# A change to a kernel

A Trainium2 kernel in raw Bass. Each change is traced through the code before it is run; then its result is given, and at the end why.

## The inputs

From the reference program:

~~~python
kernel_name = 'mk_xattn_seq_d2_seqx_r4_9bab84'
~~~

The reference program's inputs, by name, type and shape:

~~~text
x: float32 [8, 256, 256]
ctx_768: float32 [8, 77, 192]
mask_BxS2_if1: int32 [8, 77]
L0_xattn_ln1_g: float32 [4, 256]
L0_xattn_ln1_b: float32 [4, 256]
L0_xattn_w_qkv: float32 [4, 256, 3072]
L0_xattn_w_sa_o: float32 [4, 1024, 256]
L0_xattn_b_sa_o: float32 [4, 256]
L0_xattn_ln2_g: float32 [4, 256]
L0_xattn_ln2_b: float32 [4, 256]
L0_xattn_w_q: float32 [4, 256, 1024]
L0_xattn_w_kv: float32 [4, 192, 2048]
L0_xattn_w_ca_o: float32 [4, 1024, 256]
L0_xattn_b_ca_o: float32 [4, 256]
L0_xattn_ln3_g: float32 [4, 256]
L0_xattn_ln3_b: float32 [4, 256]
L0_xattn_w_ff1: float32 [4, 256, 1024]
L0_xattn_b_ff1: float32 [4, 1024]
L0_xattn_w_ff2: float32 [4, 1024, 256]
L0_xattn_b_ff2: float32 [4, 256]
L1_xattn_Wq: float32 [256, 2048]
L1_xattn_Wk: float32 [192, 2048]
L1_xattn_Wv: float32 [192, 2048]
L1_xattn_Wo: float32 [2048, 256]
L1_xattn_gamma: float32 [256]
L1_xattn_beta: float32 [256]
~~~

## The kernel

This version passes the check below. Parts that the changes do not touch are left out, as marked.

~~~python
from contextlib import ExitStack
import concourse.bass as bass
from concourse import mybir
F32 = mybir.dt.float32
F32R = mybir.dt.float32r
I32 = mybir.dt.int32
ALU = mybir.AluOpType
ACT = mybir.ActivationFunctionType
AX = mybir.AxisListType
P = 128
L = 4
B = 8
S = 256
C = 256
H = 16
D = 64
KC = 77
KP = 78
HF = 8
EPS = 1e-5
SCALE = D ** -0.5
SCALE_F = 256 ** -0.5
NPAIR = H // 2
CH = 1024
NA_LOW, NB, NC, NA_HIGH = 4, 8, 4, 4
PER_LAYER = NA_LOW + NB + NC + NA_HIGH
NSTREAM = NA_HIGH + L * PER_LAYER
NCHUNK = NSTREAM + 12
CW = (B + 1) * KP
QK_USES = 1 + NPAIR * B
LAYER_USES = 2 * QK_USES + B + 1
# ... lines 32 to 38 left out
LAYER_VUSES = 2 + A_VUSES * B + 1 + B_VUSES * B
O_AT = 0
QK_AT = [4 * CH, 5 * CH, 6 * CH, 2 * CH]
V_AT = [7 * CH, 7 * CH + 512, 3 * CH, 3 * CH + 512]
LOW_ORDER = [0, 3, 2, 1]
def build(nc, x, ctx_t, mask, wts, par, rows, rows_f, out):
    with ExitStack() as ctx:
        def sb(name, shape, dt=F32):
            return ctx.enter_context(nc.sbuf_tensor(name, shape, dt))
        def sem(name):
            return ctx.enter_context(nc.semaphore(name))
        w0h, w0l = sb("w0h", [P, 8 * CH], F32R), sb("w0l", [P, 8 * CH], F32R)
        w1h, w1l = sb("w1h", [P, 8 * CH], F32R), sb("w1l", [P, 8 * CH], F32R)
        staged = sb("staged", [P, CH])
        xres = sb("xres", [P, B + 1, 2, C])
# ... lines 54 to 62 stand in the diff
        oth, otl = sb("oth", [P, 2, S], F32R), sb("otl", [P, 2, S], F32R)
        cTh, cTl = sb("cTh", [P, 2, CW], F32R), sb("cTl", [P, 2, CW], F32R)
        brow = sb("brow", [P, 3, C])
        pk = sb("pk", [P, 20])
        ident = sb("ident", [P, P])
        stats = sb("stats", [P, 2, 6])
        mv = sb("mv", [P, 2, 2])
        vare = sb("vare", [P, 2])
        rstd = sb("rstd", [P, 2])
        half = sb("half", [P, 2])
        ones = sb("ones", [P, 1])
        eps = sb("eps", [P, 1])
        pace = sb("pace", [P, 1])
        nmax = sb("nmax", [P, 2, 4])
        nbias = sb("nbias", [P, 2, 4])
        psums = sb("psums", [P, 2, 4])
        rsum = sb("rsum", [P, 2, 4])
        sc = [ctx.enter_context(nc.psum_tensor(f"sc{i}", [P, 512], F32)) for i in range(2)]
        pt = [ctx.enter_context(nc.psum_tensor(f"pt{i}", [P, 512], F32)) for i in range(2)]
        pv = [ctx.enter_context(nc.psum_tensor(f"pv{i}", [P, 512], F32)) for i in range(2)]
        pj = ctx.enter_context(nc.psum_tensor("pj", [P, 512], F32))
        po = ctx.enter_context(nc.psum_tensor("po", [P, 512], F32))
        def f(ap):
            return ap.bitcast(F32)
# ... lines 87 to 89 left out
        w_hi = sem("w_hi")
        w_lo = sem("w_lo")
        setup_g = sem("setup_g")
        setup_v = sem("setup_v")
        met = sem("met")
        ln_st = sem("ln_st")
        ln_mv = sem("ln_mv")
        ln_ve = sem("ln_ve")
        ln_rs = sem("ln_rs")
# ... lines 99 to 109 left out
        ctx_b = sem("ctx_b")
# ... lines 111 to 148 left out
        f_ms = sem("f_ms")
        f_mb0 = sem("f_mb0")
        f_ab = sem("f_ab")
        f_ah = sem("f_ah")
        f_al = sem("f_al")
        f_sc = sem("f_sc")
        f_mb = sem("f_mb")
        f_mx = sem("f_mx")
        f_nb = sem("f_nb")
        f_ex = sem("f_ex")
        f_rc = sem("f_rc")
        f_nm = sem("f_nm")
        f_tp = sem("f_tp")
        f_ph = sem("f_ph")
        f_pl = sem("f_pl")
        f_op = sem("f_op")
        f_xr = sem("f_xr")
        f_xc = sem("f_xc")
        f_tt = sem("f_tt")
        f_th = sem("f_th")
        f_tl = sem("f_tl")
        f_st = sem("f_st")
# ... lines 171 to 177 stand in the diff
            eng.wait_ge(met, 4 * k)
        def mm3(pe, o, w, m, start, stop, lint=False):
            (wh, wl), (mh, ml) = w, m
            pe.matmul(o, wh, mh, start=start, stop=False, skip_group_check=lint)
            pe.matmul(o, wh, ml, start=False, stop=False, skip_group_check=lint)
            return pe.matmul(o, wl, mh, start=False, stop=stop, skip_group_check=lint)
        def cols(pair, a, b):
            return pair[0][:, a:b], pair[1][:, a:b]
        W0, W1 = (w0h, w0l), (w1h, w1l)
        class At:
            def __init__(self, eng, l, b, ln_stage):
                keep = (lambda v: v if isinstance(v, int) else eng.snap(v))
                self.b = b
                self.t = keep(l * B + b)
                self.heads = keep(self.t * H)
                self.pairs = keep(self.t * NPAIR)
                base, each = ((1, NPAIR), (QK_USES + 1, NPAIR), (2 * QK_USES + 1, 1))[ln_stage]
                self.uses = keep(l * LAYER_USES + b * each + base)
# ... lines 196 to 199 left out
                if ln_stage == 1:
                    self.pairs2 = keep(self.t * H)
                    self.vuses = keep(l * LAYER_VUSES + 2 + A_VUSES * B + b * B_VUSES + 1)
                    self.contexts = keep(l * (B + 1) + b)
        def xs(b):
            if isinstance(b, int):
                return xres[:, b, :, :]
            return xres[:, bass.ds(b, 1), :, :].rearrange("p o q c -> p (o q) c")
        def ln_stats(dve, b, n):
            for q in range(2):
                last = dve.bn_stats(stats[:, q, :], xs(b)[:, q, :])
            last.then_inc(ln_st, 1)
            dve.wait_ge(ln_st, n + 1)
            dve.memset(pace[:, :], 0.0)
            for q in range(2):
                last = dve.bn_aggr(mv[:, q, :], stats[:, q, :])
            last.then_inc(ln_mv, 1)
        def ln_rstd(pool, n):
            pool.wait_ge(ln_mv, n + 1)
            pool.tensor_tensor(vare[:, :], mv[:, :, 1], eps[:, :].to_broadcast([P, 2]), ALU.add).then_inc(ln_ve, 1)
            pool.wait_ge(ln_ve, n + 1)
            pool.tensor_tensor(rstd[:, :], vare[:, :], half[:, :], ALU.pow).then_inc(ln_rs, 1)
        def ln_apply(dve, b, n):
            dve.wait_ge(ln_rs, n + 1)
            dve.wait_ge(ln_hT, n + GIVEN)
# ... lines 225 to 228 left out
        def ln_turn(pe, use, n, bank=pj, full=pj_full, free=pj_free):
            pe.wait_ge(ln_nm, n + 1)
            pe.wait_ge(free, use - 1 + GIVEN)
# ... lines 232 to 243 left out
        def ln_hi(act, use, free=pj_free, hi=pj_hi):
            act.wait_ge(free, use + GIVEN)
            act.activation(hTh[:, :, :], htr[:, :, :], ACT.Copy).then_inc(hi, 1)
        def ln_lo(dve, use, hi=pj_hi):
            dve.wait_ge(hi, use)
            dve.tensor_tensor(hTl[:, :, :], htr[:, :, :], f(hTh[:, :, :]), ALU.subtract).then_inc(ln_hT, 1)
        def split_chunk(pool, reg, dst, k):
            pool.wait_ge(stg_in, k * 16)
            if isinstance(dst, int):
                hi, lo = reg[0][:, dst:dst + CH], reg[1][:, dst:dst + CH]
            else:
                hi, lo = reg[0][:, bass.ds(dst, CH)], reg[1][:, bass.ds(dst, CH)]
            pool.tensor_tensor(hi, staged[:, :], ones[:, :].to_broadcast([P, CH]), ALU.mult).then_inc(w_hi, 2)
            pool.wait_ge(w_hi, 2 * k)
            pool.tensor_tensor(lo, staged[:, :], f(hi), ALU.subtract).then_inc(w_lo, 1)
        def split_half(pool, reg, dst, before, i):
            n, half_ = before + i // 2, i % 2
            if half_ == 0:
                pool.wait_ge(stg_in, (n + 1) * 16)
            src = staged[:, half_ * 512:(half_ + 1) * 512]
            if isinstance(dst, int):
                hi, lo = (w[:, dst + half_ * 512:dst + half_ * 512 + 512] for w in reg)
            else:
                hi, lo = (w[:, bass.ds(dst + half_ * 512, 512)] for w in reg)
            pool.tensor_tensor(hi, src, ones[:, :].to_broadcast([P, 512]), ALU.mult).then_inc(w_hi, 1)
            pool.wait_ge(w_hi, n * 2 + half_ + 1)
            last = pool.tensor_tensor(lo, src, f(hi), ALU.subtract)
            if half_:
                last.then_inc(w_lo, 1)
        def a_qk_pe(pe, i, use, ln):
            pe.wait_ge(pj_free, use - 1 + GIVEN)
            pe.wait_ge(ln_hT, ln + GIVEN)
            at = QK_AT[i // 2] + (i % 2) * 512
# ... lines 277 to 282 left out
        def a_qk_act(act, i, use):
            act.wait_ge(pj_full, use)
            act.activation(qkh[:, i % 2, :], pj[:, :], ACT.Copy).then_inc(pj_hi, 1)
        def a_qk_dve(dve, i, use):
            dve.wait_ge(pj_hi, use)
            dve.tensor_tensor(qkl[:, i % 2, :], pj[:, :], f(qkh[:, i % 2, :]), ALU.subtract).then_inc(pj_free, 1)
        vb = pv[1]
        def a_v_pe(pe, v, use, ln):
            i, tile = v
            pe.wait_ge(v_free, use - 1 + GIVEN)
            pe.wait_ge(ln_hT, ln + GIVEN)
# ... lines 294 to 307 left out
        def a_v_act(act, v, use):
            hi, lo, src = v_parts(v)
            act.wait_ge(v_full, use)
            act.activation(hi, src, ACT.Copy).then_inc(v_hi, 1)
        def a_v_dve(dve, v, use):
            hi, lo, src = v_parts(v)
            dve.wait_ge(v_hi, use)
            dve.tensor_tensor(lo, src, f(hi), ALU.subtract).then_inc(v_free, 1)
        def a_slot_pe(pe, a, h, mode):
# ... lines 317 to 328 left out
            if new:
                p, j = h // 2, h % 2
                pe.wait_ge(pj_free, a.uses + p + GIVEN)
# ... lines 332 to 340 left out
            if old(3) and (new or h - 3 < 0):
                hh = (h - 3) % H
                m = hh % 2
                pe.wait_ge(a_pl, N(3))
                pe.wait_ge(v_free, a.vuses + A_V_DONE[hh // 4] - (A_VUSES if h < 3 else 0) + GIVEN)
# ... lines 346 to 371 left out
        def a_slot_act(act, a, h, mode):
            new, old = mode != "tail", (lambda k: h - k >= 0 or mode != "first")
            N = lambda k: a.heads + (h - k) + 1
            if old(2) and (new or h - 2 < 0):
# ... lines 376 to 379 left out
                act.activation(pth[:, m, :], pt[m][:, :], ACT.Copy).then_inc(a_ph, 1)
            if old(3) and (new or h - 3 < 0):
# ... lines 382 to 385 left out
                src, dst = (slice(D, P), slice(0, D)) if j == 0 else (slice(0, D), slice(D, P))
                act.activation(part[dst, :], pv[0][src, 0:S], ACT.Copy).then_inc(a_pc, 1)
            if new:
# ... lines 389 to 392 left out
                for q in range(2):
                    last = act.activation(prob[:, m, q * S:(q + 1) * S], sc[m][:, q * S:(q + 1) * S], ACT.Exp,
                                          bias=nbias[:, m, q:q + 1], scale=SCALE,
                                          accum_out=psums[:, m, q:q + 1])
# ... lines 397 to 407 left out
        def a_slot_dve(dve, a, h, mode, b):
# ... lines 409 to 411 left out
            if old(1) and (new or h - 1 < 0):
                n = (h - 1) % 2
                dve.wait_ge(a_ex, N(1))
                dve.reciprocal(rsum[:, n, 0:2], psums[:, n, 0:2]).then_inc(a_rc, 1)
# ... lines 416 to 425 left out
            if new:
                dve.wait_ge(a_sc, N(0))
                dve.tensor_reduce(nmax[:, m, 0:2], sc[m][:, :].rearrange("p (q k) -> p q k", q=2), AX.X, ALU.max,
                                  negate=True).then_inc(a_mx, 1)
# ... lines 430 to 438 left out
            if old(3) and (new or h - 3 < 0):
                hh = (h - 3) % H
# ... lines 441 to 445 left out
                dve.tensor_tensor(otr[r, p % 2, :], pv[0][r, 0:S], part[r, :], ALU.add).then_inc(a_ot, 1)
# ... lines 447 to 455 left out
        def add_bias(pool, b, st):
            bias = brow[:, st:st + 1, :].to_broadcast([P, 2, C])
            pool.tensor_tensor(xs(b), xs(b), bias, ALU.add).then_inc(xb, 1)
# ... lines 459 to 465 left out
        def a_slot_pool(pool, a, h, mode, b, l):
            new, old = mode != "tail", (lambda k: h - k >= 0 or mode != "first")
            N = lambda k: a.heads + (h - k) + 1
            if old(1) and (new or h - 1 < 0):
                v = prob[:, (h - 1) % 2, :].rearrange("p (q k) -> p q k", q=2)
                pool.wait_ge(a_rc, N(1))
                pool.tensor_tensor(v, v, rsum[:, (h - 1) % 2, 0:2].unsqueeze(2).to_broadcast([P, 2, S]),
                                   ALU.mult).then_inc(a_nm, 1)
# ... lines 474 to 493 left out
        cbh = qkh[:, :, S:S + KP]
        cbl = qkl[:, :, S:S + KP]
        def b_qk_pe(pe, i, use, ln, ctx_b):
            pe.wait_ge(pj_free, use - 1 + GIVEN)
            pe.wait_ge(ln_hT, ln + GIVEN)
# ... lines 499 to 523 left out
        def b_v_pe(pe, i, use):
            pe.wait_ge(v_free, use - 1 + GIVEN)
# ... lines 526 to 530 left out
        def b_v_act(act, i, use):
            act.wait_ge(v_full, use)
            act.activation(vhl[0:KC, i % 2, 0, :, 0:D], vb[0:KC, 0:256].rearrange("p (h d) -> p h d", h=4),
                           ACT.Copy).then_inc(v_hi, 1)
        def b_v_dve(dve, i, use):
            dve.wait_ge(v_hi, use)
            dve.tensor_tensor(vhl[0:KC, i % 2, 0, :, D:2 * D],
                              vb[0:KC, 0:256].rearrange("p (h d) -> p h d", h=4),
                              f(vhl[0:KC, i % 2, 0, :, 0:D]), ALU.subtract).then_inc(v_free, 1)
        def b_slot_pe(pe, a, p, mode, b):
# ... lines 541 to 552 left out
            if new:
                m = p % 2
                pe.wait_ge(pj_free, a.uses + p + GIVEN)
# ... lines 556 to 564 left out
            if old(3) and (new or p - 3 < 0):
# ... lines 566 to 568 left out
                pe.wait_ge(v_free, a.vuses + B_V_OF[pp // 2] - (B_VUSES if p < 3 else 0) + GIVEN)
# ... lines 570 to 577 left out
            if new and p % 2 == 0:
                if p == 0:
                    pe.wait_ge(ctx_b, a.contexts + 1)
# ... lines 581 to 594 left out
        def b_slot_act(act, a, p, mode):
            new, old = mode != "tail", (lambda k: p - k >= 0 or mode != "first")
            N = lambda k: a.pairs + (p - k) + 1
            if old(2) and (new or p - 2 < 0):
# ... lines 599 to 602 left out
                act.activation(pth[0:KC, m, :], pt[m][0:KC, :], ACT.Copy).then_inc(b_ph, 1)
            if new:
# ... lines 605 to 608 left out
                for k in range(4):
                    q, j = k // 2, k % 2
                    last = act.activation(prob[:, m, k * KC:(k + 1) * KC],
                                          sc[m][:, q * 2 * KP + j * KP:q * 2 * KP + j * KP + KC], ACT.Exp,
                                          bias=nbias[:, m, k:k + 1], scale=SCALE,
                                          accum_out=psums[:, m, k:k + 1])
# ... lines 615 to 620 left out
            if old(3) and (new or p - 3 < 0):
# ... lines 622 to 624 left out
                for j in range(2):
                    src, dst = (slice(D, P), slice(0, D)) if j == 0 else (slice(0, D), slice(D, P))
# ... lines 627 to 632 left out
        def b_slot_dve(dve, a, p, mode, b):
# ... lines 634 to 636 left out
            if old(1) and (new or p - 1 < 0):
                n = (p - 1) % 2
                dve.wait_ge(b_ex, N(1))
                dve.reciprocal(rsum[:, n, :], psums[:, n, :]).then_inc(b_rc, 1)
# ... lines 641 to 650 left out
            if new:
                dve.wait_ge(b_sc, N(0))
                dve.tensor_reduce(nmax[:, m, :], sc[m][:, 0:4 * KP].rearrange("p (g k) -> p g k", g=4)[:, :, 0:KC],
                                  AX.X, ALU.max, negate=True).then_inc(b_mx, 1)
                dve.wait_ge(b_mx, N(0))
                dve.tensor_scalar(nbias[:, m, :], nmax[:, m, :], SCALE, None, ALU.mult).then_inc(b_nb, 1)
# ... lines 657 to 674 left out
        def context_to_fixed(dve, b, free, value):
            dve.wait_ge(free, value)
            for src, dst in ((cTh, cbh), (cTl, cbl)):
                last = dve.tensor_copy(dst, f(src[:, :, b * KP:(b + 1) * KP]) if isinstance(b, int)
                                       else f(src[:, :, bass.ds(b * KP, KP)]))
            last.then_inc(ctx_b, 1)
# ... lines 681 to 703 left out
        f1 = [sc[0], sc[1], pt[0], pt[1]]
        def c_slot_pe(pe, a, m, mode):
# ... lines 706 to 721 left out
            if new:
                pe.wait_ge(ln_hT, a.lns + 1 + GIVEN)
# ... lines 724 to 761 left out
        def c_slot_pool(pool, a, m, mode, b):
            N = lambda k: a.pairs + (m - k) + 1
            if m == 2:
                ln_rstd(pool, a.lns + 1)
            pool.wait_ge(c_gh, N(0))
            pool.tensor_tensor(g_lo[m % 4], g_raw[m % 4], f(g_hi[m % 4]), ALU.subtract).then_inc(c_gw, 1)
# ... lines 768 to 770 left out
        def run(eng, stage, l, bar, pre, slot, slots, tails):
            def at(b):
                return At(eng, l, b, stage)
            a = at(0)
            pre(a)
            for i in range(slots):
                slot(a, i, "first", 0)
            with eng.Fori(1, B) as b:
                a = at(b)
                for i in range(slots):
                    slot(a, i, "steady", b)
            a = at(B)
            for i in range(tails):
                slot(a, i, "tail", B)
            barrier(eng, bar)
        ctx_raw0 = prob[:, :, :].rearrange("p m n -> p (m n)")[:, 0:CW]
        ctx_raw1 = brow[:, :, :].rearrange("p m n -> p (m n)")[:, 0:CW]
        KOH, PAIRC = 312, 4 * KC
        END = 3 * L
        G_COLS = HF * KOH
# ... lines 791 to 833 stand in the diff
                if u >= 4:
                    pe.wait_ge(f_al, u - 3)
                for e in range(2):
                    for dc in range(2):
                        w = h * 512 + dc * 256
                        last = mm3(pe, f1[u % 4][:, e * 256:(e + 1) * 256],
# ... lines 840 to 1050 stand in the diff
            sp.sem_inc(out_done, 16)
            sp.dma_start(xres[:, 0:B, :, :], x.rearrange("b (q p) c -> p b q c", p=P)).then_inc(x_in, 16)
            for e, raw in enumerate((ctx_raw0, ctx_raw1)):
                sp.dma_start(raw, ctx_t[e, :, :]).then_inc(ctx_in, 16)
            sp.dma_start(staged[:, :], wts[0, :, :]).then_inc(stg_in, 16)
            with sp.Fori(1, NSTREAM) as k:
                sp.wait_ge(w_lo, k)
                sp.dma_start(staged[:, :], wts[bass.ds(k, 1), :, :].rearrange("o p n -> p (o n)"))\
                    .then_inc(stg_in, 16)
            final_sync(sp)
        def layers(eng, body):
            with eng.Fori(0, L) as l:
                body(l)
        @block.tensor
        def _(pe):
            pe.wait_ge(setup_g, 4)
            pe.wait_ge(w_lo, NA_HIGH)
            def body(l):
# ... lines 1069 to 1072 left out
                def a_slot(a, h, mode, b):
                    if mode == "first":
                        need = {7: 2, 10: 3, 15: 4}
                        if h in need:
                            pe.wait_ge(w_lo, l * PER_LAYER + NA_HIGH + need[h])
# ... lines 1078 to 1088 left out
        def _(act):
            def params(l):
                act.dma_start(pk[:, :], par[bass.ds(l, 1), :, :].rearrange("o p n -> p (o n)"))\
                    .then_inc(par_in, 16)
                act.dma_start(brow[:, :, :], rows[bass.ds(l, 1), :, :].rearrange("o r c -> (o r c)")
# ... lines 1094 to 1099 left out
                    ln_hi(act, a.vuses - 1, v_free, v_hi)
                    a_qk_act(act, 0, a.uses)
                    a_v_act(act, A_V[15], a.vuses)
                run(act, 0, l, 3 * l + 1, pre_a, lambda a, h, mode, b: a_slot_act(act, a, h, mode), H, 3)
                def pre_b(a):
                    ln_hi(act, a.vuses, v_free, v_hi)
                    act.wait_ge(zeroed, l + 1)
                    b_qk_act(act, 0, a.uses)
                run(act, 1, l, 3 * l + 2, pre_b, lambda a, p, mode, b: b_slot_act(act, a, p, mode), NPAIR, 3)
                run(act, 2, l, 3 * l + 3, lambda a: ln_hi(act, a.uses),
                    lambda a, m, mode, b: c_slot_act(act, a, m, mode), 8, 0)
            layers(act, body)
            final_act(act)
        @block.vector
        def _(dve):
# ... lines 1115 to 1122 stand in the diff
            dve.memset(eps[:, :], EPS).then_inc(setup_v, 1)
            dve.wait_ge(x_in, 16)
            dve.wait_ge(setup_v, 4)
            def body(l):
                def pre_a(a):
                    ln_stats(dve, 0, a.lns)
                    ln_apply(dve, 0, a.lns)
                    dve.wait_ge(par_in, (l + 1) * 32)
                    ln_raw(dve, 0, a.vuses - 1, vb, v_full, v_free)
                    ln_lo(dve, a.vuses - 1, v_hi)
                    a_qk_dve(dve, 0, a.uses)
                run(dve, 0, l, 3 * l + 1, pre_a,
                    lambda a, h, mode, b: a_slot_dve(dve, a, h, mode, b), H, 7)
                def pre_b(a):
                    dve.memset(f(vhl[:, :, 1, :, :]), 0.0).then_inc(zeroed, 1)
                    ln_stats(dve, 0, a.lns)
                    context_to_fixed(dve, 0, setup_g, 4)
# ... lines 1140 to 1155 left out
        def _(pool):
            pool.memset(ident[:, :], 0.0).then_inc(setup_g, 1)
            pool.wait_ge(setup_g, 1)
            pool.affine_select(out=ident[:, :], in_=ident[:, :], compare_op=ALU.not_equal, fill=1.0, base=0,
# ... lines 1160 to 1250 left out
~~~

## The check

Each version is built for the chip and then run in the instruction-level simulator with its race detector on. The run must end, and the outputs must be finite and agree with the reference within bounds. A version can fail by a data race, a semaphore race, a deadlock, NaN or inf, wrong values, a read of memory that it has not written, or a refusal by the build. The simulator fills memory that was never written with NaN and refuses most reads of bytes that still belong to an earlier tile.

## Change 1, to the kernel above

~~~diff
--- before.py
+++ after.py
@@ -54,9 +54,11 @@
         norm = sb("norm", [P, 2, C])
         htr = norm
         hTh, hTl = sb("hTh", [P, 2, S], F32R), sb("hTl", [P, 2, S], F32R)
+        prob = sb("prob", [P, 2, 512])
+        with nc.sbuf_tensor("landed", [P, 6 * CH], F32) as landed:
+            pass
         qkh, qkl = sb("qkh", [P, 2, 512], F32R), sb("qkl", [P, 2, 512], F32R)
         vhl = sb("vhl", [P, 2, 2, 4, 128], F32R)
-        prob = sb("prob", [P, 2, 512])
         pth, ptl = sb("pth", [P, 2, 512], F32R), sb("ptl", [P, 2, 512], F32R)
         part = sb("part", [P, S])
         otr = sb("otr", [P, 2, S])
@@ -171,7 +173,10 @@
         f_xn = sem("f_xn")
         f_y = sem("f_y")
         out_done = sem("out_done")
-        f_in = [sem(f"f_in{i}") for i in range(2)]
+        f_in = [sem(f"f_in{i}") for i in range(8)]
+        fv_ab = sem("fv_ab")
+        fv_ah = sem("fv_ah")
+        fv_al = sem("fv_al")
         GIVEN = 1
         def barrier(eng, k):
             eng.drain().then_inc(met, 1)
@@ -791,43 +796,75 @@
         VO_AT = 2 * G_COLS
         MB = brow[:, :, :].rearrange("p m n -> p (m n)")[:, 0:B * KC]
         GB = xres[:, B, :, :]
-        stage2 = [staged[:, :], prob[:, :, :].rearrange("p m n -> p (m n)")]
         yout = otr
+        landing = [*(landed[:, i * CH:(i + 1) * CH] for i in range(4)), staged[:, :],
+                   prob[:, :, :].rearrange("p m n -> p (m n)"),
+                   *(landed[:, i * CH:(i + 1) * CH] for i in range(4, 6))]
+        NLAND = len(landing)
+        FINAL_ORDER = ([("w", 0), ("w", 1), ("u", 0), ("u", 1), ("w", 2), ("u", 2), ("u", 3), ("w", 3), ("u", 4),
+                        ("u", 5), ("w", 4), ("w", 5), ("u", 6), ("u", 7), ("w", 6), ("w", 7), ("u", 8), ("u", 9),
+                        ("w", 8), ("w", 9), ("u", 10), ("u", 11), ("w", 10), ("w", 11)]
+                       + [("u", u) for u in range(12, 16)])
+        def span(a, n):
+            return slice(a, a + n) if isinstance(a, int) else bass.ds(a, n)
         def final_sync(sp):
             for i in range(12):
-                k = NSTREAM + i
-                if i < 2:
+                if i == 0:
+                    sp.wait_ge(met, 4 * (END - 1))
+                if i == 4:
+                    sp.wait_ge(w_lo, NSTREAM)
+                if i == 5:
                     sp.wait_ge(met, 4 * END)
-                else:
-                    sp.wait_ge(w_lo, k - 1)
-                sp.dma_start(stage2[i % 2], wts[k, :, :]).then_inc(f_in[i % 2], 16)
-            sp.wait_ge(w_lo, NCHUNK)
+                if i >= NLAND:
+                    sp.wait_ge(w_lo, NSTREAM + i - NLAND + 1)
+                sp.dma_start(landing[i % NLAND], wts[NSTREAM + i, :, :]).then_inc(f_in[i % NLAND], 16)
             sp.dma_start(staged[:, 0:B * KC].bitcast(I32), mask.rearrange("b k -> (b k)").partition_broadcast(P))\
                 .then_inc(f_ms, 16)
             sp.dma_start(GB, rows_f.rearrange("r c -> (r c)").partition_broadcast(P)
                          .rearrange("p (r c) -> p r c", r=2)).then_inc(f_ms, 16)
-            def store(b):
+            with sp.Fori(0, B) as b:
                 sp.wait_ge(f_y, b + 1)
-                o = out.rearrange("b (q p) c -> b p q c", p=P)
-                o = o[b] if isinstance(b, int) else o[bass.ds(b, 1), :, :, :].rearrange("o p q c -> p (o q) c")
-                sp.dma_start(o, yout[:, :, :]).then_inc(out_done, 16)
-            with sp.Fori(0, B) as b:
-                store(b)
+                sp.dma_start(out[bass.ds(b, 1), :, :].rearrange("o (q p) c -> p (o q) c", p=P), yout[:, :, :])\
+                    .then_inc(out_done, 16)
             sp.wait_ge(out_done, 16 * B + 16)
-        def unit_evac_act(act, u, n, dst, part_=P):
-            m = u[1]
-            act.wait_ge(f_ab, u[0] + 1)
-            act.activation(dst[0], f1[m][0:part_, 0:n], ACT.Copy).then_inc(f_ah, 1)
-        def unit_evac_dve(dve, u, n, dst, part_=P):
-            m = u[1]
-            dve.wait_ge(f_ah, u[0] + 1)
-            dve.tensor_tensor(dst[1], f1[m][0:part_, 0:n], f(dst[0]), ALU.subtract).then_inc(f_al, 1)
-        def g_dst(h, c):
+        def unit_evac_act(act, u, n, dst):
+            act.wait_ge(f_ab, u + 1)
+            act.activation(dst[0], f1[u % 4][:, 0:n], ACT.Copy).then_inc(f_ah, 1)
+        def unit_evac_dve(dve, u, n, dst):
+            dve.wait_ge(f_ah, u + 1)
+            dve.tensor_tensor(dst[1], f1[u % 4][:, 0:n], f(dst[0]), ALU.subtract).then_inc(f_al, 1)
+        def product_dst(u):
+            base = 4096 * (u // 8) + (u % 8) * 512
+            return cols(W1, base, base + 512)
+        def chunk_dst(i):
+            j = (i - 4) // 2
+            at = i * CH if i < 4 else (j * CH if i % 2 == 0 else 4096 + j * CH)
+            return cols(W0, at, at + CH)
+        def g_dst(i):
+            h, c = i // 2, i % 2
             return cols(W0, c * G_COLS + h * KOH, c * G_COLS + (h + 1) * KOH)
         def vo_dst(i):
             return [w[0:KC, VO_AT + i * 512:VO_AT + (i + 1) * 512] for w in W0]
-        HALF_UNITS = 16 + 4 * 4
+        def halves(eng, before, slot):
+            for hb in range(2):
+                before(hb)
+                for k in range(4):
+                    slot(4 * hb, 0, k, "first")
+                with eng.Fori(1, 4) as b4:
+                    t = eng.snap(b4 + hb * 4)
+                    for k in range(4):
+                        slot(t, b4, k, "steady")
+                for k in range(4):
+                    slot(4 * hb + 4, 4, k, "tail")
         def final_pe(pe):
+            def turn(t):
+                pe.wait_ge(f_xc, t + 1)
+                for c in range(2):
+                    for q in range(2):
+                        last = pe.transpose(pj[:, c * S + q * P:c * S + (q + 1) * P],
+                                            norm[:, q, c * P:(c + 1) * P], ident[:, :])
+                last.then_inc(f_tt, 1)
+            turn(0)
             for u in range(16):
                 h, second = u % 8, u // 8
                 pe.wait_ge(w_lo, NSTREAM + (4 + 2 * (h // 2) + 2 if second else h // 2 + 1))
@@ -840,211 +877,226 @@
                                    cols(W0, w + e * P, w + (e + 1) * P), cols(W0, 4096 + w, 4096 + w + 256),
                                    dc == 0, dc == 1)
                 last.then_inc(f_ab, 1)
-            def half_(hb):
-                base = 16 + HALF_UNITS * hb
+            def before(hb):
+                if hb:
+                    pe.wait_ge(f_mb, 16)
+                    pe.wait_ge(f_pl, 16)
                 for i in range(16):
+                    u = 16 + 16 * hb + i
                     h, c = i // 2, i % 2
-                    pe.wait_ge(f_al, base + i - 3)
-                    if i == 0:
-                        pe.wait_ge(f_al, base)
+                    pe.wait_ge(f_al, u - 3)
+                    if u == 16:
+                        pe.wait_ge(f_al, 16)
                     for e in range(2):
                         w = (h * 2 + e) * 256 + c * P
-                        last = mm3(pe, f1[i % 4][:, 0:KOH], cols(W1, w, w + P),
-                                   (ctxh(cTh, e, hb), ctxh(cTl, e, hb)), e == 0, e == 1)
+                        last = mm3(pe, f1[u % 4][:, 0:KOH], cols(W1, w, w + P),
+                                   (cTh[:, e, hb * KOH:(hb + 1) * KOH], cTl[:, e, hb * KOH:(hb + 1) * KOH]),
+                                   e == 0, e == 1)
                     last.then_inc(f_ab, 1)
-                with pe.Fori(0, 4) as b4:
-                    batch(hb, b4)
-            def ctxh(t, e, hb):
-                return t[:, e, hb * KOH:(hb + 1) * KOH]
-            def batch(hb, b4):
-                t = pe.snap(b4 + hb * 4)
-                u0 = pe.snap(t * 4 + 16 + 16 * (hb + 1))
-                n4 = pe.snap(t * 4)
-                pe.wait_ge(f_xc, t + 1)
-                for c in range(2):
-                    for q in range(2):
-                        last = pe.transpose(pj[:, c * S + q * P:c * S + (q + 1) * P],
-                                            norm[:, q, c * P:(c + 1) * P], ident[:, :])
-                last.then_inc(f_tt, 1)
-                pe.wait_ge(ctx_b, t + L * (B + 1) + 1)
-                pe.wait_ge(f_al, u0)
-                for i in range(4):
+                pe.wait_ge(f_al, 32 + 16 * hb)
+            def slot(t, b4, k, mode):
+                new, old = mode != "tail", (lambda j: k - j >= 0 or mode != "first")
+                N = lambda j: t * 4 + (k - j) + 1
+                if new:
+                    if k == 0:
+                        pe.wait_ge(f_tl, t + 1)
+                    if old(2):
+                        pe.wait_ge(f_mb, N(2))
+                    q, hh, m = k % 2, k // 2, k % 2
+                    for c in range(2):
+                        g = [w[:, c * G_COLS + hh * 4 * KOH:c * G_COLS + (hh + 1) * 4 * KOH]
+                             .rearrange("p (h n) -> p h n", h=4)[:, :, span(b4 * KP, KP)] for w in W0]
+                        last = mm3(pe, sc[m][:, 0:KOH],
+                                   (hTh[:, c, q * P:(q + 1) * P], hTl[:, c, q * P:(q + 1) * P]), g,
+                                   c == 0, c == 1)
+                    last.then_inc(f_sc, 1)
+                if old(1) and (new or k < 1):
+                    m = (k - 1) % 2
+                    pe.wait_ge(f_nm, N(1))
+                    if old(3):
+                        pe.wait_ge(f_pl, N(3))
+                    for h in range(4):
+                        last = pe.transpose(pt[m][0:KC, h * P:(h + 1) * P],
+                                            prob[:, m, h * KC:(h + 1) * KC], ident[:, :])
+                    last.then_inc(f_tp, 1)
+                if new:
+                    if k == 0:
+                        pe.wait_ge(ctx_b, t + L * (B + 1) + 1)
+                    if old(2):
+                        pe.wait_ge(fv_al, N(2))
                     for e in range(2):
-                        m = [w[:, 4096 + i * 1024:4096 + (i + 1) * 1024].rearrange("p (h e c) -> p h e c", h=2, e=2)
+                        m = [w[:, 4096 + k * 1024:4096 + (k + 1) * 1024].rearrange("p (h e c) -> p h e c", h=2, e=2)
                              [:, :, e, :] for w in W1]
-                        last = mm3(pe, f1[i][0:KC, :], (cbh[:, e, 0:KC], cbl[:, e, 0:KC]), m, e == 0, e == 1)
-                    last.then_inc(f_ab, 1)
-                pe.wait_ge(f_al, u0 + 4)
-                pe.wait_ge(f_tl, t + 1)
-                for k in range(6):
-                    if k < 4:
-                        q, hh, m = k // 2, k % 2, k % 2
-                        if k >= 2:
-                            pe.wait_ge(f_mb, n4 + k - 1)
-                        for c in range(2):
-                            g = [w[:, c * G_COLS + hh * 4 * KOH:c * G_COLS + (hh + 1) * 4 * KOH]
-                                 .rearrange("p (h n) -> p h n", h=4)[:, :, bass.ds(b4 * KP, KP)] for w in W0]
-                            last = mm3(pe, sc[m][:, 0:KOH],
-                                       (hTh[:, c, q * P:(q + 1) * P], hTl[:, c, q * P:(q + 1) * P]), g,
-                                       c == 0, c == 1)
-                        last.then_inc(f_sc, 1)
-                    if 1 <= k < 5:
-                        m = (k - 1) % 2
-                        pe.wait_ge(f_nm, n4 + k)
-                        for h in range(4):
-                            last = pe.transpose(pt[m][0:KC, h * P:(h + 1) * P],
-                                                prob[:, m, h * KC:(h + 1) * KC], ident[:, :])
-                        last.then_inc(f_tp, 1)
-                    if k >= 2:
-                        m, q, hh = k % 2, (k - 2) // 2, k % 2
-                        pe.wait_ge(f_pl, n4 + k - 1)
-                        for h in range(4):
-                            w = VO_AT + (hh * 4 + h) * 256
-                            last = mm3(pe, po[:, q * C:(q + 1) * C],
-                                       (pth[0:KC, m, h * P:(h + 1) * P], ptl[0:KC, m, h * P:(h + 1) * P]),
-                                       [x_[0:KC, w:w + 256] for x_ in W0],
-                                       k == 2 and h == 0, hh == 1 and h == 3, lint=True)
-                        last.then_inc(f_op, 1)
-            for hb in range(2):
-                half_(hb)
+                        last = mm3(pe, pv[k % 2][0:KC, :], (cbh[:, e, 0:KC], cbl[:, e, 0:KC]), m, e == 0, e == 1)
+                    last.then_inc(fv_ab, 1)
+                if old(2) and (new or k < 2):
+                    kk = (k - 2) % 4
+                    q, hh, m = kk % 2, kk // 2, kk % 2
+                    pe.wait_ge(f_pl, N(2))
+                    pe.wait_ge(fv_al, t * 4 - (4 if k < 2 else 0) + 2 * hh + 2)
+                    if kk == 0 and (mode != "first" or t):
+                        pe.wait_ge(f_xr, t)
+                    for h in range(4):
+                        w = VO_AT + (hh * 4 + h) * 256
+                        last = mm3(pe, po[:, q * C:(q + 1) * C],
+                                   (pth[0:KC, m, h * P:(h + 1) * P], ptl[0:KC, m, h * P:(h + 1) * P]),
+                                   [x_[0:KC, w:w + 256] for x_ in W0],
+                                   kk == 0 and h == 0, hh == 1 and h == 3, lint=True)
+                    last.then_inc(f_op, 1)
+                if new and k == 2:
+                    pe.wait_ge(f_tl, t + 1)
+                    turn(t + 1)
+            halves(pe, before, slot)
         def final_act(act):
-            for u in range(16):
-                base = 4096 * (u // 8) + (u % 8) * 512
-                unit_evac_act(act, (u, u % 4), 512, cols(W1, base, base + 512))
-            for hb in range(2):
-                base = 16 + HALF_UNITS * hb
+            def x_hi(t):
+                act.wait_ge(f_tt, t + 1)
+                act.activation(hTh[:, :, :], pj[:, :].rearrange("p (c n) -> p c n", c=2), ACT.Copy).then_inc(f_th, 1)
+            x_hi(0)
+            for what, i in FINAL_ORDER:
+                if what == "u":
+                    unit_evac_act(act, i, 512, product_dst(i))
+                    continue
+                act.wait_ge(f_in[i % NLAND], 16 * (i // NLAND + 1))
+                if i >= 4:
+                    act.wait_ge(f_ab, 2 * ((i - 4) // 2) + 2)
+                act.activation(chunk_dst(i)[0], landing[i % NLAND], ACT.Copy).then_inc(w_hi, 2)
+            def before(hb):
+                act.wait_ge(f_ab, 16)
+                if hb:
+                    act.wait_ge(f_sc, 16)
                 for i in range(16):
-                    if i == 0:
-                        act.wait_ge(f_ab, 16)
-                        if hb:
-                            act.wait_ge(f_op, 16)
-                    unit_evac_act(act, (base + i, i % 4), KOH, g_dst(i // 2, i % 2))
-                with act.Fori(0, 4) as b4:
-                    t = act.snap(b4 + hb * 4)
-                    u0 = act.snap(t * 4 + 16 + 16 * (hb + 1))
-                    n4 = act.snap(t * 4)
-                    act.wait_ge(f_tt, t + 1)
-                    act.activation(hTh[:, :, :], pj[:, :].rearrange("p (c n) -> p c n", c=2), ACT.Copy)\
-                        .then_inc(f_th, 1)
-                    for i in range(4):
-                        unit_evac_act(act, (u0 + i, i), 512, vo_dst(i), KC)
-                    for k in range(5):
-                        if k >= 1:
-                            m = (k - 1) % 2
-                            act.wait_ge(f_tp, n4 + k)
-                            if k >= 3:
-                                act.wait_ge(f_op, n4 + k - 2)
-                            act.activation(pth[0:KC, m, :], pt[m][0:KC, :], ACT.Copy).then_inc(f_ph, 1)
-                        if k < 4:
-                            m = k % 2
-                            act.wait_ge(f_nb, n4 + k + 1)
-                            for h in range(4):
-                                v = prob[:, m, h * KC:(h + 1) * KC]
-                                last = act.activation(v, v, ACT.Exp, bias=nbias[:, m, h:h + 1], scale=SCALE_F,
-                                                      accum_out=psums[:, m, h:h + 1])
-                            last.then_inc(f_ex, 1)
+                    unit_evac_act(act, 16 + 16 * hb + i, KOH, g_dst(i))
+            def slot(t, b4, k, mode):
+                new, old = mode != "tail", (lambda j: k - j >= 0 or mode != "first")
+                N = lambda j: t * 4 + (k - j) + 1
+                if old(1) and (new or k < 1):
+                    m = (k - 1) % 2
+                    act.wait_ge(f_tp, N(1))
+                    if old(3):
+                        act.wait_ge(f_op, N(3))
+                    act.activation(pth[0:KC, m, :], pt[m][0:KC, :], ACT.Copy).then_inc(f_ph, 1)
+                if not new:
+                    return
+                if k == 3:
+                    act.wait_ge(f_sc, N(0))
+                    x_hi(t + 1)
+                m = k % 2
+                act.wait_ge(f_nb, N(0))
+                for h in range(4):
+                    v = prob[:, m, h * KC:(h + 1) * KC]
+                    last = act.activation(v, v, ACT.Exp, bias=nbias[:, m, h:h + 1], scale=SCALE_F,
+                                          accum_out=psums[:, m, h:h + 1])
+                last.then_inc(f_ex, 1)
+                act.wait_ge(fv_ab, N(0))
+                if mode != "first" or t:
+                    act.wait_ge(f_op, t * 4 - (2 if k < 2 else 0))
+                act.activation(vo_dst(k)[0], pv[k % 2][0:KC, :], ACT.Copy).then_inc(fv_ah, 1)
+            halves(act, before, slot)
         def final_dve(dve):
-            for i in range(12):
-                k = NSTREAM + i
-                j = (i - 4) // 2
-                dst = i * CH if i < 4 else (j * CH if i % 2 == 0 else 4096 + j * CH)
-                dve.wait_ge(f_in[i % 2], 16 * (i // 2 + 1))
-                if i >= 4:
-                    if i % 2 == 0:
-                        dve_units(dve, 2 * j, 2 * j + 2)
-                    dve.wait_ge(f_ab, 2 * j + 2)
-                hi, lo = cols(W0, dst, dst + CH)
-                src = stage2[i % 2]
-                dve.tensor_copy(hi, src).then_inc(w_hi, 2)
-                dve.wait_ge(w_hi, 2 * k + 2)
-                dve.tensor_tensor(lo, src, f(hi), ALU.subtract).then_inc(w_lo, 1)
-            dve_units(dve, 8, 16)
-            dve.wait_ge(w_lo, NCHUNK)
+            def x_copy(t):
+                dve.tensor_copy(norm[:, :, :], xs(t)).then_inc(f_xc, 1)
+            def x_lo(t):
+                dve.wait_ge(f_th, t + 1)
+                dve.tensor_tensor(hTl[:, :, :], pj[:, :].rearrange("p (c n) -> p c n", c=2), f(hTh[:, :, :]),
+                                  ALU.subtract).then_inc(f_tl, 1)
+            x_copy(0)
+            x_lo(0)
+            for what, i in FINAL_ORDER:
+                if what == "u":
+                    unit_evac_dve(dve, i, 512, product_dst(i))
+                    continue
+                hi, lo = chunk_dst(i)
+                dve.wait_ge(w_hi, 2 * (NSTREAM + i + 1))
+                dve.tensor_tensor(lo, landing[i % NLAND], f(hi), ALU.subtract).then_inc(w_lo, 1)
             zeros = prob[:, :, :].rearrange("p m n -> p (m n)")[:, 0:B * KC]
             dve.memset(MB, float("-inf")).then_inc(f_mb0, 1)
             dve.memset(zeros, 0.0).then_inc(f_mb0, 1)
             dve.wait_ge(f_ms, 32)
             dve.wait_ge(f_mb0, 2)
             dve.copy_predicated(MB, staged[:, 0:B * KC].bitcast(I32), zeros).then_inc(f_mb0, 1)
-            dve.wait_ge(f_mb0, 3)
-            for hb in range(2):
-                base = 16 + HALF_UNITS * hb
+            def before(hb):
                 for i in range(16):
-                    unit_evac_dve(dve, (base + i, i % 4), KOH, g_dst(i // 2, i % 2))
-                with dve.Fori(0, 4) as b4:
-                    t = dve.snap(b4 + hb * 4)
-                    u0 = dve.snap(t * 4 + 16 + 16 * (hb + 1))
-                    n4 = dve.snap(t * 4)
-                    dve.wait_ge(f_xn, t * 2 + GIVEN)
-                    dve.tensor_copy(norm[:, :, :], xs(t)).then_inc(f_xc, 1)
-                    context_to_fixed(dve, t, f_xr, t + GIVEN)
-                    dve.wait_ge(f_th, t + 1)
-                    dve.tensor_tensor(hTl[:, :, :], pj[:, :].rearrange("p (c n) -> p c n", c=2), f(hTh[:, :, :]),
-                                      ALU.subtract).then_inc(f_tl, 1)
-                    for i in range(4):
-                        unit_evac_dve(dve, (u0 + i, i), 512, vo_dst(i), KC)
-                    for k in range(5):
-                        if k < 4:
-                            m = k % 2
-                            dve.wait_ge(f_sc, n4 + k + 1)
-                            if k >= 2:
-                                dve.wait_ge(f_tp, n4 + k - 1)
-                            v = prob[:, m, 0:PAIRC].rearrange("p (h k) -> p h k", h=4)
-                            bias = MB[:, bass.ds(t * KC, KC)].unsqueeze(1).to_broadcast([P, 4, KC])
-                            dve.tensor_tensor(v, sc[m][:, 0:KOH].rearrange("p (h k) -> p h k", h=4)[:, :, 0:KC],
-                                              bias, ALU.add).then_inc(f_mb, 1)
-                            dve.wait_ge(f_mb, n4 + k + 1)
-                            dve.tensor_reduce(nmax[:, m, :], v, AX.X, ALU.max, negate=True).then_inc(f_mx, 1)
-                            dve.wait_ge(f_mx, n4 + k + 1)
-                            dve.tensor_scalar(nbias[:, m, :], nmax[:, m, :], SCALE_F, None, ALU.mult)\
-                                .then_inc(f_nb, 1)
-                        if k >= 1:
-                            m = (k - 1) % 2
-                            dve.wait_ge(f_ph, n4 + k)
-                            dve.tensor_tensor(ptl[0:KC, m, :], pt[m][0:KC, :], f(pth[0:KC, m, :]), ALU.subtract)\
-                                .then_inc(f_pl, 1)
-                        if k < 4:
-                            m = k % 2
-                            dve.wait_ge(f_ex, n4 + k + 1)
-                            dve.reciprocal(rsum[:, m, :], psums[:, m, :]).then_inc(f_rc, 1)
-                    dve.wait_ge(f_op, n4 + 4)
-                    dve.tensor_tensor(norm[:, :, :], po[:, :].rearrange("p (q c) -> p q c", q=2), norm[:, :, :],
-                                      ALU.add)\
+                    unit_evac_dve(dve, 16 + 16 * hb + i, KOH, g_dst(i))
+                dve.wait_ge(f_mb0, 3)
+            def slot(t, b4, k, mode):
+                new, old = mode != "tail", (lambda j: k - j >= 0 or mode != "first")
+                N = lambda j: t * 4 + (k - j) + 1
+                if old(1) and (new or k < 1):
+                    m = (k - 1) % 2
+                    dve.wait_ge(f_ex, N(1))
+                    dve.reciprocal(rsum[:, m, :], psums[:, m, :]).then_inc(f_rc, 1)
+                    dve.wait_ge(fv_ah, N(1))
+                    hi, lo = vo_dst((k - 1) % 4)
+                    dve.tensor_tensor(lo, pv[m][0:KC, :], f(hi), ALU.subtract).then_inc(fv_al, 1)
+                if new and k == 0:
+                    if mode == "first" and t == 0:
+                        context_to_fixed(dve, t, w_lo, NCHUNK)
+                    else:
+                        context_to_fixed(dve, t, fv_al, t * 4)
+                if k == 2 and mode != "first":
+                    dve.wait_ge(f_op, t * 4)
+                    dve.tensor_tensor(xs(t - 1), po[:, :].rearrange("p (q c) -> p q c", q=2), xs(t - 1), ALU.add)\
                         .then_inc(f_xr, 1)
-                    dve.wait_ge(f_xr, t + 1 + GIVEN)
+                if new:
+                    m = k % 2
+                    dve.wait_ge(f_sc, N(0))
+                    if old(2):
+                        dve.wait_ge(f_tp, N(2))
+                    v = prob[:, m, 0:PAIRC].rearrange("p (h k) -> p h k", h=4)
+                    bias = MB[:, span(t * KC, KC)].unsqueeze(1).to_broadcast([P, 4, KC])
+                    dve.tensor_tensor(v, sc[m][:, 0:KOH].rearrange("p (h k) -> p h k", h=4)[:, :, 0:KC],
+                                      bias, ALU.add).then_inc(f_mb, 1)
+                    dve.wait_ge(f_mb, N(0))
+                    dve.tensor_reduce(nmax[:, m, :], v, AX.X, ALU.max, negate=True).then_inc(f_mx, 1)
+                    dve.wait_ge(f_mx, N(0))
+                    dve.tensor_scalar(nbias[:, m, :], nmax[:, m, :], SCALE_F, None, ALU.mult)\
+                        .then_inc(f_nb, 1)
+                if old(1) and (new or k < 1):
+                    m = (k - 1) % 2
+                    dve.wait_ge(f_ph, N(1))
+                    dve.tensor_tensor(ptl[0:KC, m, :], pt[m][0:KC, :], f(pth[0:KC, m, :]), ALU.subtract)\
+                        .then_inc(f_pl, 1)
+                if new and k == 0:
+                    dve.wait_ge(f_tt, t + 1)
+                    x_copy(t + 1)
+                if new and k == 3:
+                    x_lo(t + 1)
+                if k == 2 and mode != "first":
+                    dve.wait_ge(f_xr, t)
                     for q in range(2):
-                        last = dve.bn_stats(stats[:, q, :], norm[:, q, :])
+                        last = dve.bn_stats(stats[:, q, :], xs(t - 1)[:, q, :])
                     last.then_inc(f_st, 1)
-                    dve.wait_ge(f_st, t + 1)
+                    dve.wait_ge(f_st, t)
                     dve.memset(pace[:, :], 0.0)
                     for q in range(2):
                         last = dve.bn_aggr(mv[:, q, :], stats[:, q, :])
                     last.then_inc(ln_mv, 1)
-                    dve.wait_ge(ln_rs, t + 27 * L + 1)
-                    dve.wait_ge(out_done, t * 16 + 16)
+                    dve.wait_ge(ln_mv, t + 27 * L)
+                    dve.wait_ge(out_done, t * 16)
                     for q in range(2):
-                        last = dve.tensor_scalar(yout[:, q, :], norm[:, q, :], mv[:, q, 0:1], rstd[:, q:q + 1],
-                                                 ALU.subtract, ALU.mult)
+                        last = dve.scalar_tensor_tensor(yout[:, q, :], xs(t - 1)[:, q, :], mv[:, q, 0:1],
+                                                        GB[:, 0, :], ALU.subtract, ALU.mult)
                     last.then_inc(f_xn, 1)
-                    dve.wait_ge(f_xn, t * 2 + 1 + GIVEN)
-                    dve.tensor_tensor(yout[:, :, :], yout[:, :, :], GB[:, 0:1, :].to_broadcast([P, 2, C]), ALU.mult)\
-                        .then_inc(f_xn, 1)
-                    dve.wait_ge(f_xn, t * 2 + 2 + GIVEN)
-                    dve.tensor_tensor(yout[:, :, :], yout[:, :, :], GB[:, 1:2, :].to_broadcast([P, 2, C]), ALU.add)\
-                        .then_inc(f_y, 1)
-        def dve_units(dve, first, end):
-            for u in range(first, end):
-                base = 4096 * (u // 8) + (u % 8) * 512
-                unit_evac_dve(dve, (u, u % 4), 512, cols(W1, base, base + 512))
+                if k == 3 and mode != "first":
+                    dve.wait_ge(ln_rs, t + 27 * L)
+                    dve.wait_ge(f_xn, t)
+                    for q in range(2):
+                        last = dve.scalar_tensor_tensor(yout[:, q, :], yout[:, q, :], rstd[:, q:q + 1],
+                                                        GB[:, 1, :], ALU.mult, ALU.add)
+                    last.then_inc(f_y, 1)
+            halves(dve, before, slot)
         def final_pool(pool):
-            with pool.Fori(0, B) as t:
-                for k in range(4):
-                    m = k % 2
+            def slot(t, b4, k, mode):
+                new, old = mode != "tail", (lambda j: k - j >= 0 or mode != "first")
+                if old(1) and (new or k < 1):
+                    m = (k - 1) % 2
                     v = prob[:, m, 0:PAIRC].rearrange("p (h k) -> p h k", h=4)
-                    pool.wait_ge(f_rc, t * 4 + k + 1)
+                    pool.wait_ge(f_rc, t * 4 + k)
                     pool.tensor_tensor(v, v, rsum[:, m, :].unsqueeze(2).to_broadcast([P, 4, KC]), ALU.mult)\
                         .then_inc(f_nm, 1)
-                ln_rstd(pool, t + 27 * L)
+                if k == 3 and mode != "first":
+                    ln_rstd(pool, t - 1 + 27 * L)
+            halves(pool, lambda hb: None, slot)
         block = ctx.enter_context(nc.Block())
         @block.sync
         def _(sp):
@@ -1115,8 +1167,6 @@
             dve.sem_inc(pj_free, GIVEN)
             dve.sem_inc(v_free, GIVEN)
             dve.sem_inc(ln_hT, GIVEN)
-            dve.sem_inc(f_xr, GIVEN)
-            dve.sem_inc(f_xn, GIVEN)
             dve.memset(half[:, :], -0.5).then_inc(setup_v, 1)
             dve.memset(xres[:, B, :, :], 0.0).then_inc(setup_v, 1)
             dve.memset(ones[:, :], 1.0).then_inc(setup_v, 1)
~~~

### Trace

1. Diff in order.
 - `prob` moves before `qkh`. `landed` [P, 6*CH] is opened and closed at once, so later tensors take its bytes.
 - `f_in` grows to 8 semaphores; `fv_ab`, `fv_ah`, `fv_al` are new.
 - `stage2` gives way to `landing` (8 places), with `FINAL_ORDER`.
 - `final_sync` gets new waits and loses `sp.wait_ge(w_lo, NCHUNK)`.
 - Evacuation helpers take a plain unit number; `halves` drives first/steady/tail slots.
 - `final_pe`, `final_act`, `final_dve`, `final_pool` are rewritten around `sc`, `pt`, `pv`, `po`, `pj`, and the hi split of the last chunks moves to ScalarE.
 - The two GIVEN increments of `f_xr` and `f_xn` go.

2. Which bytes does `landed` share? It is 6*1024*4 = 24576 bytes per partition. The tensors after it are `qkh` 4096, `qkl` 4096, `vhl` 2*2*4*128*4 = 8192, `pth` 4096, `ptl` 4096, together 24576. So landing places 0 and 1 are `qkh` and `qkl`, 2 and 3 are `vhl`, 4 is `staged`, 5 is `prob`, 6 and 7 are `pth` and `ptl`. No net space is added, since the released bytes are reused.

3. Are the early loads safe against the last layer? Chunk 0 waits `met` 4*(END-1) = 44, the end of phase B of layer 3 (`3 * l + 2` = 11). Chunks 0 to 3 then land in `qkh`, `qkl`, `vhl` while phase C runs. The printed part of C uses `g_raw`, `g_hi`, `g_lo`, whose places are left out, so that part cannot be decided. Chunk 5 onward waits `met` 48, which covers `prob`, `pth`, `ptl`.

4. Chunk 4 goes to `staged` after `w_lo` >= NSTREAM. The last streamed chunk has been split by then, and its hi product precedes its lo through `w_hi`. This load is ordered.

5. Reuse of places: `NLAND` = 8. Chunk 8 enters place 0 after `w_lo` >= NSTREAM+1, chunk 9 place 1 after +2, chunk 10 place 2 after +3, chunk 11 place 3 after +4. VectorE increments `w_lo` once per chunk in the order 0, 1, 2, ..., 11 of `FINAL_ORDER`, each after `w_hi` shows that ScalarE finished the same chunk. So each of these four waits frees exactly its own place.

6. What comes next on SP? The line `sp.dma_start(staged[:, 0:B * KC].bitcast(I32), mask...)` writes columns 0 to 615 of place 4. The highest `w_lo` value that SP has waited for is NSTREAM + 11 - 8 + 1 = NSTREAM+4, which reports chunks 0, 1, 2 and 3. Is chunk 4 out of `staged` by then? Its lo is the fifth increment, NSTREAM+5. The order after `("w", 3)` is `("u", 4), ("u", 5), ("w", 4)`, so ScalarE and VectorE still have two evacuations to do before reading `staged`.

7. Could another path order it? SP never waits on any `f_in`, `w_hi`, `f_ab` or `f_al` in `final_sync`. The earlier waits, `met` 48 and `w_lo` NSTREAM, lie before these reads. ScalarE's read `act.activation(chunk_dst(i)[0], landing[4], ...)` waits `f_in[4]` >= 16 and `f_ab` >= 2, neither of which holds the mask DMA back. VectorE's `f_ms` >= 32 comes after its own chunk work and protects the later mask read. The removed `sp.wait_ge(w_lo, NCHUNK)` was the line that ordered this write, and nothing replaces it. Even the chunk 4 DMA and the mask DMA on the same queue are not ordered by a direct wait: the Trainium skill's DMA page says that two DMAs through the same engine are not ordered in their writes and that the completion semaphore is what orders them. The stronger conflict is the mask write against both reads of chunk 4.

8. Is the GB load exposed too? It writes `xres[:, B]` after `met` 48, when the layers are done. `x_copy(8)` reads that slot at the end of t = 7, but only after `f_ms` >= 32. That read is ordered and its value is unused.

9. `prob` as place 5: VectorE clears `zeros` after unit 15, whose `f_ab` needs `w_lo` >= NSTREAM+4+2*3+2 = NSTREAM+12. Both reads of chunk 5 are finished by then.

10. `cbh` and `cbl` lie in places 0 and 1, which hold chunks 8 and 9. `context_to_fixed(dve, t, w_lo, NCHUNK)` at t = 0 waits for all twelve; later ones wait `fv_al` >= 4t, and each `fv_al` follows the value matmul through `fv_ab` and `fv_ah`. Ordered.

11. Slot loop, t = 0: the PE scores wait `f_tl` >= 1; at k = 2, `turn(1)` needs `f_xc` >= 2, issued by VectorE at k = 0 after `f_tt` >= 1. ScalarE at k = 3 waits `f_sc` >= 4 and then `f_tt` >= 2 before overwriting `hTh`. PE sends both without needing ScalarE's k = 3. For t = 3 the values are 16 and 5. The tail of the half, t = 4, finishes the `f_op` 16 matmuls and lets VectorE send `f_xr` 4, which t = 4's second slot group awaits. No cycle appears.

12. Start values after the GIVEN removal: VectorE sends `f_xr` 1 for t-1 = 0 and waits `f_xr` >= t = 1; `out_done` was seeded with 16, and `out_done` >= 16t holds for t = 1. The counts agree. The store of batch b waits `f_y` >= b+1, sent once per batch.

13. `scalar_tensor_tensor` takes SBUF operands starting at partition 0, with [P, 1] scalars and [P, C] tensors, so quadrants agree. `pv` banks are read by ScalarE and then VectorE through `fv_ah`, and reused after `fv_al`.

14. Weighing: the slot rewrite holds where printed. The mask load against chunk 4 in `staged` is unordered on every schedule, since the wait value is one short of that place. A detector that looks at ordering should report it before values are compared; were the DMA also early, weights would be corrupted. The forecast is a data race on `staged`.

Verdict before the run: it fails with a data race (chance of passing: 5 in 100).

### Result

The version failed with a data race.

~~~text
RaceCondition: Single-core race (core 0)
WRITE(staged) without proper synchronization with prior op WRITE(staged) that updates f_in4 to 16, but this WRITE only waited on f_in4 >= 0. Both are SDMA packets (numbered per (queue, engine) ring, over the whole run, in the order their producers registered them): prior is packets on HWDGE queue of SP (qSPDynamicHW) engines 0,1,2,3,4,5,6,7,8,9,10,11,12,13,14,15 (#91 on engine 0); current is packets on HWDGE queue of SP (qSPDynamicHW) engines 0,1,2,3,4,5,6,7,8,9,10,11,12,13,14,15 (#99 on engine 0): same ring (engine 0), but no packet from #91 up to (not including) #99 carries DMB or WB, and a  [cut]
Prior Instruction I-76 :  SP DMACopy wait:S[w_lo]>=84 out=[dt.float32@staged_set:[[1024, 128], [1, 1024]]] in=[dt.float32@in_wts_set+11534336:[[1024, 128], [1, 1024]]] queue=qSPDynamicHW mode=Copy oob_is_err=True cce_op=AluOpType.bypass single_packet=False ant_dge_precooked=True  update:S[f_in4]+=16
Current Instruction I-89 :  SP DMACopy out=[dt.int32@staged_set:[[1024, 128], [1, 616]]] in=[dt.int32@in_mask_set:[[0, 128], [1, 616]]] queue=qSPDynamicHW mode=Copy oob_is_err=True cce_op=AluOpType.bypass single_packet=False ant_dge_precooked=True  update:S[f_ms]+=16
~~~

## Trying a fix

Steps 6 and 7 found it. Prior I-76 is chunk 4, with `w_lo` >= 84 (NSTREAM) and `f_in4` raised to 16; current I-89 is the 616-column mask load. The cut message faults their writes. The load needs `w_lo` >= 89, chunk 4's own count.

~~~diff
--- before.py
+++ after.py
@@ -819,4 +819,5 @@
                     sp.wait_ge(w_lo, NSTREAM + i - NLAND + 1)
                 sp.dma_start(landing[i % NLAND], wts[NSTREAM + i, :, :]).then_inc(f_in[i % NLAND], 16)
+            sp.wait_ge(w_lo, NSTREAM + 5)
             sp.dma_start(staged[:, 0:B * KC].bitcast(I32), mask.rearrange("b k -> (b k)").partition_broadcast(P))\
                 .then_inc(f_ms, 16)
~~~

The fifth `w_lo` increment follows VectorE's read of chunk 4; through `w_hi` it follows ScalarE's read, and through `f_in4` the landing. No unit or chunk needs the mask, and VectorE reaches `f_ms` only after all twelve, so the wait closes no cycle. Place 4 has no second chunk. What remains is a fault hidden later in the rewritten slots, whose counts, traced over both halves, agree; a pass is likely. Chance of passing: 85 in 100.

The patched version passed the check.

The run confirms that the added wait removes the reported race and that the check finds no other; the patched version was not run on a chip. The patch cures the fault. It gives up issuing the mask load before chunk 4 is split. The `GB` load, which does not touch `staged`, now stands behind the same wait; issuing `GB` first and placing the wait directly before the mask load would spare it that order.

## Why change 1 failed

The deciding rule is in the message and in the Trainium skill's DMA page alike: a shared ring does not by itself order two writes; a wait that stands behind the first DMA's completion semaphore does. Before the change, `sp.wait_ge(w_lo, NCHUNK)` kept the mask load behind every chunk's landing and split. A chip can be harmed: the mask may overwrite chunk 4 before it is split, spoiling weights.

The trace in hindsight. The forecast was right. Step 6 decided it by counting the last wait against the place that the mask load reuses. Step 7 also named the pair that the message reports, chunk 4's DMA against the mask DMA, though it ranked the write against the reads higher; the message shows only the write pair, and the later reads are exposed by the same missing wait.

Step 8 is false in "at the end of t = 7": `x_copy(t + 1)` stands under `if new and k == 0`, so it runs in slot 0 of t = 7.

Step 6 says too much of ScalarE in "still have two evacuations to do". Units 4 and 5 need `w_lo` only up to NSTREAM+3, so ScalarE may have evacuated both, and even read chunk 4, before VectorE raises `w_lo` to NSTREAM+4. The sentence holds for VectorE, whose read of `staged` is enough for the conflict.

Step 3 stayed open on the left-out places of `g_raw`, `g_hi` and `g_lo`. The patched version keeps those early loads and passed, so the check found no fault there. The try named only the rewritten slots as what remained, but it rested on these left-out lines too.

To carry over. When a change spreads DMAs over several buffers and drops or lowers a wait, count for each later write into one of those buffers whether some wait ordered before it covers that buffer's own load and its readers.
